# A change to a kernel

A Trainium2 kernel in Tile. Each change is traced through the code before it is run; then its result is given, and at the end why.

## The inputs

From the reference program:

~~~python
kernel_name = 'mk_flamingo_gated_d1_seqx_r4_399f49'
~~~

The reference program's inputs, by name, type and shape:

~~~text
x: float32 [8, 512, 256]
ctx_768: float32 [8, 1024, 192]
mask_BxS_bf1: bool [8, 512]
mask_BxS2_bf1: bool [8, 1024]
g_xattn: float32 [1]
g_ffn: float32 [1]
L0_xattn_Wq: float32 [256, 128]
L0_xattn_Wk: float32 [192, 128]
L0_xattn_Wv: float32 [192, 256]
L0_xattn_W_film_in: float32 [256, 512]
L0_xattn_b_film_in: float32 [512]
L0_xattn_W_film_out: float32 [256, 512]
L0_xattn_b_film_out: float32 [512]
L0_xattn_g_norm_in: float32 [256]
L0_xattn_b_norm_in: float32 [256]
L0_xattn_g_norm_out: float32 [256]
L0_xattn_b_norm_out: float32 [256]
L0_xattn_g_ffn: float32 [256]
L0_xattn_b_ffn: float32 [256]
L0_xattn_W1: float32 [256, 1024]
L0_xattn_b1: float32 [1024]
L0_xattn_W2: float32 [1024, 256]
L0_xattn_b2: float32 [256]
L0_xattn_log_dt: float32 [256]
L0_xattn_A_re: float32 [256, 64]
L0_xattn_A_im: float32 [256, 64]
L0_xattn_C_re: float32 [256, 64]
L0_xattn_C_im: float32 [256, 64]
L0_xattn_D_skip: float32 [256]
L0_xattn_mod_gate: float32 []
L0_ffn_gate_w: float32 [256, 8]
L0_ffn_sh_gate: float32 [256, 512]
L0_ffn_sh_up: float32 [256, 512]
L0_ffn_sh_down: float32 [512, 256]
L0_ffn_rt_gate: float32 [8, 256, 512]
L0_ffn_rt_up: float32 [8, 256, 512]
L0_ffn_rt_down: float32 [8, 512, 256]
~~~

## The kernel

This version passes the check below. Parts that the changes do not touch are left out, as marked.

~~~python
import math
from functools import partial
from contextlib import ExitStack
import numpy as np
import concourse.bass as bass
import concourse.tile as tile
from concourse import mybir
from concourse.masks import make_identity
from concourse._compat import with_exitstack
F32 = mybir.dt.float32
BF16 = mybir.dt.bfloat16
U8 = mybir.dt.uint8
U32 = mybir.dt.uint32
I32 = mybir.dt.int32
AF = mybir.ActivationFunctionType
ALU = mybir.AluOpType
AX = mybir.AxisListType
PSUM = bass.MemoryType.PSUM
P = 128
EPS = 1e-5
NEG = -1e30
TAKEN = -3e38
EPS32 = 2.0 ** -23
MAGIC = 12582912.0
PI_IN = 3.1415925
C1 = 6.28125
C2 = 2.0 * math.pi - C1
NA, NCC = 16, 32
DC = 32
HOP = {"PE": 0.28, "DVE": 0.15, "ACT": 0.22, "POOL": 0.18, "SP": 0.1, "DMA": 0.1}
TABLES = {"Exp": "e", "Tanh": "e", "Gelu": "g", "Silu": "s", "Sin": "t"}
class Op:
    __slots__ = ("i", "eng", "fn", "cost", "lat", "table", "acc", "succ", "npred", "est", "tiles", "end", "start", "what", "k")
class Plan:
    def __init__(self, nc):
        self.nc = nc
        self.ops = []
        self.noting = False
        self.lead = 0
        self.seen = {}
        self.tiles = {}
        self.queues = {}
    def engine(self, name, real):
        plan = self
        class Proxy:
            def __getattr__(self, method):
                f = getattr(real, method)
                def call(*args, **kw):
                    if not plan.noting:
                        return f(*args, **kw)
                    plan.note(name, method, partial(f, *args, **kw), args, kw)
                return call
        return Proxy()
# ... lines 54 to 64 left out
        row = 1
        for n in list(t.shape)[1:]:
            row *= n
        p0, lo = divmod(ap.offset, row)
# ... lines 69 to 104 left out
    def note_dma(self, eng, fn, out, ins, whole=False):
        if not self.noting:
            return fn()
        op = Op()
        op.eng, op.fn, op.table, op.cost = eng, fn, None, 0.9
        op.what = ("dma", out.tensor.name if hasattr(out, "tensor") else out.name)
        op.lat = 2.9 + self.width(out) * P * 4 / WIRE
        self.add(op, ins, [out], whole)
# ... lines 113 to 147 left out
    def width(v):
        n = 1
        for k in list(v.shape)[1:]:
            n *= k
        return n
    def add(self, op, ins, outs, whole=False):
# ... lines 154 to 157 left out
        for writes, aps in ((False, ins), (True, outs)):
            for ap in aps:
# ... lines 160 to 174 left out
                else:
                    rs.append((p0, p1, lo, hi, op.i))
                meta = getattr(t, "tag_meta", None)
                if meta is not None:
# ... lines 179 to 190 left out
    def order(self):
# ... lines 192 to 194 left out
        wire = 0.0
        left = {t: len(v[1]) for t, v in self.tiles.items()}
        last = {t: 0.0 for t in self.tiles}
        slots = {}
# ... lines 199 to 203 left out
        def offer(op):
            op.npred -= 1
            if op.npred == 0:
                avail[op.eng].append(op)
        for op in ops:
            op.npred += 1 + len(op.tiles)
        def grant(q):
            s = slots[id(q)]
            while s and q[2] < len(q[1]):
                t = q[1][q[2]]
                q[2] += 1
                at = min(s)
                s.remove(at)
                for i in self.tiles[t][1]:
                    ops[i].est = max(ops[i].est, at)
                    offer(ops[i])
# ... lines 220 to 224 left out
        while len(done) < total:
# ... lines 226 to 263 left out
            for t in o.tiles:
                left[t] -= 1
                last[t] = max(last[t], fin)
                if left[t] == 0:
                    q = self.tiles[t][0]
                    slots[id(q)].append(last[t] + 0.15)
# ... lines 270 to 273 left out
    def ahead(self, gen, lead):
        while True:
            self.lead = lead
            end = next(gen, StopIteration) is StopIteration
            self.lead = 0
            if end:
                return
            yield
    def issue(self, tc):
        self.noting = False
        ET = mybir.EngineType
        with tc.manual_schedule(engines={ET.PE, ET.DVE, ET.Activation, ET.Pool, ET.SP}):
            for o in self.order():
                o.fn()
SLOW = 1.1
SWITCH = 100
WIRE = 350e3
NPREP = 13
LEAD_A, LEAD_P = 0, 0
BETWEEN = 3
def bc(ap, axis, n):
    ap = ap.unsqueeze(axis)
    shape = list(ap.shape)
    shape[axis] = n
    return ap.broadcast_to(shape)
@with_exitstack
def tile_kernel(ctx: ExitStack, tc: tile.TileContext, a: dict, out: bass.AP):
    nc = tc.nc
    x, cx = a["x"], a["ctx_768"]
    B, T, D = x.shape
    G, DV = cx.shape[1:]
    H, DH = 4, 32
    KTOP = 32
    HID = a["L0_xattn_W1"].shape[1]
    NST = a["L0_xattn_A_re"].shape[1]
    NE, _, NI = a["L0_ffn_rt_gate"].shape
    NT, NG, DK = T // P, G // P, DV // 2
    ND, NH, NIC, NF = D // P, HID // P, NI // P, T // P
    L = T // 2
    NL, NFFT = L // P, 2 * L
    SCALE = 1.0 / float(np.sqrt(np.float32(DH)))
    CAP = B * T + P
    DX = D + 1
    NBLK = B * T // P + NE - 1
    FIRST = 1
    TAKE = {b: NF for b in range(FIRST + 1, B - 1)}
    TAKE[FIRST] = NF * (FIRST + 1) - 5
    TAKE[B - 1] = NBLK - 1 - sum(TAKE.values())
    const = ctx.enter_context(tc.tile_pool(name="const", bufs=1))
    wpool = ctx.enter_context(tc.tile_pool(name="wpool", bufs=5))
    pa = ctx.enter_context(tc.tile_pool(name="pa", bufs=1))
    pk = ctx.enter_context(tc.tile_pool(name="pk", bufs=2))
    pq = ctx.enter_context(tc.tile_pool(name="pq", bufs=4))
    pr = ctx.enter_context(tc.tile_pool(name="pr", bufs=1))
    dr = ctx.enter_context(tc.tile_pool(name="dr", bufs=1, space=bass.MemoryType.DRAM))
    ps_sc = ctx.enter_context(tc.tile_pool(name="ps_sc", bufs=1, space=PSUM))
    ps_ac = ctx.enter_context(tc.tile_pool(name="ps_ac", bufs=1, space=PSUM))
    ps_mm = ctx.enter_context(tc.tile_pool(name="ps_mm", bufs=4, space=PSUM))
    ctx.enter_context(nc.allow_non_contiguous_dma(reason="small vectors"))
    plan = Plan(nc)
    V, S, GP, TE, SY = (plan.engine(n, e) for n, e in (
# ... lines 335 to 337 left out
    def bank(name):
        return ps_mm.tile([P, 512], F32, tag="mm", name=name)
    ident = const.tile([P, P], F32, name="ident")
    make_identity(nc, ident)
    ones = const.tile([P, P], F32, name="ones")
    V.memset(ones, 1.0)
    ones16 = const.tile([P, P], BF16, name="ones16")
    V.memset(ones16, 1.0)
    before16 = const.tile([P, P], BF16, name="before16")
    V.memset(before16, 1.0)
    GP.affine_select(before16, before16, pattern=[[1, P]], compare_op=ALU.is_gt, fill=0.0,
                     base=0, channel_multiplier=-1)
    plan.noting = True
    mhalf = const.tile([P, NT], F32, name="mhalf")
    V.memset(mhalf, -0.5)
    alt = const.tile([P, 1], F32, name="alt")
    junk = const.tile([P, G], BF16, name="junk")
    junk2 = const.tile([P, D], BF16, name="junk2")
    def load_x(b, pool, tag):
        t = pool.tile([P, NT, D], F32, tag=tag, name=f"{tag}{b}")
        SY.dma_start(t, x[b].rearrange("(c p) d -> p c d", p=P))
        return t
    def prepare(b, s):
        s.xt = load_x(b, pk, "xt")
        s.cx = pk.tile([P, NG, DV], F32, tag="cx", name=f"cx{b}")
        halves = 2 if b == 0 else 1
        for i in range(halves):
            cs = slice(i * NG // halves, (i + 1) * NG // halves)
            (nc.sync if b else nc.scalar).dma_start(
                s.cx[:, cs], cx[b].rearrange("(c p) d -> p c d", p=P)[:, cs])
        yield
        mu = pk.tile([P, NT], F32, tag="mu", name=f"mu{b}")
        va = pk.tile([P, 3, NT], F32, tag="va", name=f"va{b}")
# ... lines 371 to 382 left out
        GP.tensor_tensor(s.rs2, s.rs2, mhalf, ALU.pow)
        yield
        s.kT = pk.tile([P, G], F32, tag="kT", name=f"kT{b}")
        for q in range(G // 512):
            cT = pa.tile([DK, 2, 512], F32, tag="cT", name=f"cT{b}_{q}")
            for k in range(2):
                p_ = bank(f"pc{b}_{k}_{q}")
                for i in range(4):
                    TE.transpose(p_[:DK, i * P : (i + 1) * P],
                                 s.cx[:, q * 4 + i, k * DK : (k + 1) * DK], ident)
                S.copy(cT[:, k, :], p_[:DK])
            yield
            p_ = bank(f"pk{b}_{q}")
            for k in range(2):
                TE.matmul(p_, wk[:, k, :], cT[:, k, :], start=(k == 0), stop=(k == 1))
            S.copy(s.kT[:, q * 512 : (q + 1) * 512], p_)
        yield
        for t in range(NT):
            S.activation(s.xt[:, t, :], s.xt[:, t, :], AF.Copy, scale=rs[:, t : t + 1])
        xT = pa.tile([P, ND, T], F32, tag="cT", name=f"xT{b}")
        for c in range(ND):
            p_ = bank(f"px{b}_{c}")
            for t in range(NT):
                TE.transpose(p_[:, t * P : (t + 1) * P], s.xt[:, t, c * P : (c + 1) * P], ident)
            S.copy(xT[:, c, :], p_)
        yield
        s.qT = pk.tile([P, T], F32, tag="qT", name=f"qT{b}")
        p_ = bank(f"pq{b}")
        for c in range(ND):
            TE.matmul(p_, wq[:, c, :], xT[:, c, :], start=(c == 0), stop=(c == ND - 1))
        S.copy(s.qT, p_)
        yield
    def masks(b, s):
        vm = pk.tile([P, G], U8, tag="e", name=f"vm{b}")
        S.dma_start(vm, a["mask_BxS2_bf1"][b : b + 1, :].broadcast_to([P, G]))
        s.mb = pk.tile([P, G], BF16, tag="sg", name=f"mb{b}")
        V.tensor_scalar(s.mb, vm, -NEG, NEG, ALU.mult, ALU.add)
        nv = pk.tile([P, 2], F32, tag="mu", name=f"nv{b}")
        V.tensor_reduce(nv[:, 0:1], vm, AX.X, ALU.max)
        V.reciprocal(nv[:, 1:2], nv[:, 0:1])
        s.tw = pk.tile([P, NT], F32, tag="lnrs", name=f"tw{b}")
        V.tensor_mul(nv[:, 0:1], nv[:, 0:1], nv[:, 1:2])
        V.tensor_scalar(s.tw, tmask[:, b * NT : (b + 1) * NT], nv[:, 0:1], None, ALU.mult)
    states = [St() for _ in range(B)]
    for b, s_ in enumerate(states):
        s_.prep = plan.ahead(prepare(b, s_), LEAD_P)
    next(states[0].prep)
    wq = const.tile([P, ND, P], F32, name="wq")
    SY.dma_start(wq, a["L0_xattn_Wq"].rearrange("(c p) n -> p c n", p=P))
    wk = const.tile([DK, 2, P], F32, name="wk")
    SY.dma_start(wk, a["L0_xattn_Wk"].rearrange("(c p) n -> p c n", p=DK))
    tmask = const.tile([P, B * NT], F32, name="tmask")
    mk = const.tile([P, B * (G + T) // P], U8, name="mk")
    cnt = const.tile([P, B * NT * H], F32, name="cnt")
    ftab = const.tile([P, 3, NL, L], F32, name="ftab")
    wf = const.tile([DK + 1, 2, 4 * D], F32, name="wf")
    b2r = const.tile([P, D], BF16, name="b2r")
    gate = const.tile([P, ND, NE], F32, name="gate")
    gout = const.tile([P, D], F32, name="gout")
    bout = const.tile([P, D], F32, name="bout")
    gff = const.tile([P, ND], F32, name="gff")
    bff = const.tile([P, ND], F32, name="bff")
    b1 = const.tile([P, NH], F32, name="b1")
    scal = const.tile([P, 3], F32, name="scal")
    iota8 = const.tile([P, NE], F32, name="iota8")
    iotab = const.tile([P, NBLK], F32, name="iotab")
    iotap = const.tile([P, NBLK], F32, name="iotap")
    capse = const.tile([P, NE], F32, name="capse")
    blim = const.tile([P, 2, NBLK], F32, name="blim")
    tid = const.tile([P, B * NT], I32, name="tid")
    xtab = dr.tile([NE * CAP + P, DX], F32, name="xtab")
    cum = const.tile([P, NT + 1, NE], BF16, name="cum")
    pdone = const.tile([P, NE], F32, name="pdone")
    pre = const.tile([P, 4, 2 * NE], F32, name="pre")
    base = const.tile([P, NE + 1], F32, name="base")
    blk = {b: const.tile([P, 2, n], I32, name=f"blk{b}") for b, n in TAKE.items()}
    few = const.tile([P, 1], F32, name="few")
    free = const.tile([P, NE], I32, name="free")
    for t_ in (cum, pdone, pre):
        GP.memset(t_, 0.0)
    GP.memset(base, float(1 << 20))
    GP.memset(blim[:, 0], float(NE - 1))
    GP.memset(blim[:, 1], float(NE * CAP))
    kf = [const.tile([P, NL, 3, D], F32, name=f"kf{i}") for i in range(2)]
    def row(v, n):
        return v.rearrange("(o d) -> o d", o=1).broadcast_to([n, v.shape[0]])
    def ln_stats(src, name):
        st = pk.tile([P, NT, 6], F32, tag="lnst", name=f"st_{name}")
        mv = pk.tile([P, NT, 2], F32, tag="lnmv", name=f"mv_{name}")
        rs = pk.tile([P, NT], F32, tag="lnrs", name=f"rs_{name}")
        ms = pk.tile([P, NT], F32, tag="lnms", name=f"ms_{name}")
# ... lines 474 to 481 left out
    def normalise(dst, src, rs, ms):
        for t in range(NT):
            S.activation(dst[:, t, :], src[:, t, :], AF.Identity, bias=ms[:, t : t + 1],
                         scale=rs[:, t : t + 1])
    def transposed(src, tag, name, g=None, b=None):
        t_ = pr.tile([P, ND, T], F32, tag=tag, name=name)
        for c in range(ND):
            p_ = bank(f"{name}_p{c}")
            for t in range(NT):
                TE.transpose(p_[:, t * P : (t + 1) * P], src[:, t, c * P : (c + 1) * P], ident)
            if g is None:
                S.copy(t_[:, c, :], p_)
            else:
                S.activation(t_[:, c, :], p_, AF.Identity, bias=b[:, c : c + 1], scale=g[:, c : c + 1])
        return t_
    def spectrum(src, f, r, name):
        p_ = bank(name)
        blocks = src.rearrange("p (b c) d -> p c b d", b=2)
        for c in range(NL):
            TE.matmul(p_, ftab[:, r, c, f * P : (f + 1) * P], blocks[:, c],
                      start=(c == 0), stop=(c == NL - 1))
        return p_.rearrange("p (b d) -> p b d", b=2)
    def setup():
        q = SY
        us = pr.tile([P, 8, D], F32, tag="yf", name="us")
        raws = pr.tile([P, 4, D], F32, tag="xe", name="raws")
        ats = pr.tile([P, 4, D], F32, tag="hT", name="ats")
        dds = pr.tile([P, 4, D], F32, tag="xr", name="dds")
        q.dma_start(alt, a["alt"].rearrange("(p o) -> p o", o=1))
        ld = us[:, 6, :]
        q.dma_start(ld, row(a["L0_xattn_log_dt"], P))
        for i, n in enumerate(("A_re", "A_im", "C_re", "C_im")):
            r = raws[:, i, :].rearrange("p (c h n) -> p c h n", c=ND, h=2)
            for h in range(2):
                q.dma_start(r[:, :, h, :], a["L0_xattn_" + n].rearrange("(c p) n -> p c n", p=P))
        q.dma_start(scal[:, 0:1], row(a["L0_xattn_mod_gate"], P))
        q.dma_start(scal[:, 1:2], row(a["g_xattn"], P))
        q.dma_start(scal[:, 2:3], row(a["g_ffn"], P))
        wv = pk.tile([DK, 2, D], F32, tag="ga", name="wv")
        q.dma_start(wv, a["L0_xattn_Wv"].rearrange("(c p) n -> p c n", p=DK))
        film_w = [wtile(n, a["L0_xattn_W_" + n]) for n in ("film_in", "film_out")]
        q.dma_start(wf[DK : DK + 1, 0, : 2 * D], row(a["L0_xattn_b_film_in"], 1))
        q.dma_start(wf[DK : DK + 1, 0, 2 * D :], row(a["L0_xattn_b_film_out"], 1))
        b2 = pk.tile([1, D], F32, tag="mn", name="b2")
        q.dma_start(b2, row(a["L0_xattn_b2"], 1))
        gin = pk.tile([DK + 1, 2, D], F32, tag="sg", name="gin")
        q.dma_start(gin[:, 0], row(a["L0_xattn_g_norm_in"], DK + 1))
        q.dma_start(gin[:, 1], row(a["L0_xattn_b_norm_in"], DK + 1))
        ft = a["ftab"].rearrange("(c p two) r f -> p two r c f", p=P, two=2)
        for i, r in enumerate((0, 1, 1)):
            SY.dma_start(ftab[:, i], ft[:, 0, r, :NL, :L])
        altc = a["alt"].rearrange("(p o) -> p o", o=1)
        altr = a["alt"].rearrange("(o p) -> o p", o=1)
        for c in range(NL):
            SY.dma_start(ftab[:, 1, c, 0:1], altc)
            SY.dma_start(ftab[0:1, 2, 0, c * P : (c + 1) * P], altr)
        q.dma_start(gout, row(a["L0_xattn_g_norm_out"], P))
        q.dma_start(bout, row(a["L0_xattn_b_norm_out"], P))
        q.dma_start(gff, a["L0_xattn_g_ffn"].rearrange("(c p) -> p c", p=P))
        q.dma_start(bff, a["L0_xattn_b_ffn"].rearrange("(c p) -> p c", p=P))
        q.dma_start(b1, a["L0_xattn_b1"].rearrange("(c p) -> p c", p=P))
        q.dma_start(gate, a["L0_ffn_gate_w"].rearrange("(c p) e -> p c e", p=P))
        dskip = const.tile([1, D], F32, name="dskip")
        q.dma_start(dskip, row(a["L0_xattn_D_skip"], 1))
        for m, k, n in ((a["mask_BxS2_bf1"], 0, B * G // P), (a["mask_BxS_bf1"], B * G // P, B * T // P)):
            q.dma_start(mk[:, k : k + n], m.rearrange("b (q g) -> (b q) g", g=n))
        zrow = pk.tile([P, DX], F32, tag="xb", name="zrow")
        GP.memset(zrow, 0.0)
        GP.memset(zrow[:, D : D + 1].bitcast(I32), 1 << 20)
        q.dma_start(xtab[NE * CAP :, :], zrow)
        yield
        io = const.tile([P, NBLK], I32, name="io")
        GP.iota(io, pattern=[[1, NBLK]], base=0, channel_multiplier=0)
        ioc = const.tile([P, NBLK], F32, name="ioc")
        GP.tensor_copy(ioc, io)
        ioa = const.tile([P, NA], F32, name="ioa")
        GP.tensor_scalar(ioa, ioc[:, :NA], float(NCC), None, ALU.mult)
        GP.tensor_copy(iota8, ioc[:, :NE])
        GP.tensor_scalar(iotap, ioc, float(P), None, ALU.mult)
        GP.tensor_scalar(capse, iota8, float(CAP), None, ALU.mult)
        GP.tensor_copy(iotab, ioc)
        GP.iota(tid, pattern=[[P, B * NT]], base=0, channel_multiplier=1)
        S.activation(scal[:, 1:3], scal[:, 1:3], AF.Tanh)
        p_ = bank("p_wv")
        for c in range(ND):
            for k in range(2):
                TE.transpose(p_[:, c * DV + k * DK : c * DV + (k + 1) * DK],
                             wv[:, k, c * P : (c + 1) * P], ident[:DK, :DK])
        wvT = pk.tile([P, ND, DV], F32, tag="t2", name="wvT")
        S.copy(wvT.rearrange("p c v -> p (c v)"), p_[:, : ND * DV])
        for i, w in enumerate(film_w):
            for k in range(2):
                p_ = bank(f"p_wf{i}_{k}")
                for c in range(ND):
                    TE.matmul(p_[:DK], wvT[:, c, k * DK : (k + 1) * DK], w[:, c, :],
                              start=(c == 0), stop=(c == ND - 1))
                V.tensor_scalar(wf[:DK, k, i * 2 * D : (i + 1) * 2 * D], p_[:DK],
                                scal[:DK, 0:1], 1.0 / H, ALU.mult, ALU.mult)
            r_ = wf[DK : DK + 1, 0, i * 2 * D : (i + 1) * 2 * D]
            g_ = scal[DK : DK + 1, 0:1]
            V.tensor_scalar(r_[:, :D], r_[:, :D], g_, 1.0, ALU.mult, ALU.add)
            V.tensor_scalar(r_[:, D:], r_[:, D:], g_, None, ALU.mult)
        for k, n in enumerate((DK + 1, DK)):
            sc_, sh_ = wf[:n, k, :D], wf[:n, k, D : 2 * D]
            t_ = pk.tile([DK + 1, D], F32, tag="ga", name=f"gb{k}")
            GP.tensor_mul(t_[:n], sc_, gin[:n, 1])
            GP.tensor_add(sh_, sh_, t_[:n])
            GP.tensor_mul(sc_, sc_, gin[:n, 0])
        GP.memset(b2r, 0.0)
        b3 = pk.tile([1, 3, D], BF16, tag="sg", name="b3")
        for i in range(3):
            GP.tensor_copy(b3[:, i, :], b2)
            GP.tensor_sub(b2, b2, b3[:, i, :])
        q.dma_start(b2r[0:3, :], b3)
        for t_ in (gout, bout):
            GP.tensor_scalar(t_, t_, scal[:, 1:2], None, ALU.mult)
        yield
        kx, rx, px, dt = (us[:, i, :] for i in range(4))
        V.tensor_scalar(kx, ld, 1.0 / math.log(2.0), MAGIC, ALU.mult, ALU.add)
        V.tensor_scalar(kx, kx, MAGIC, None, ALU.subtract)
        V.tensor_scalar(kx, kx, -126.0, 127.0, ALU.max, ALU.min)
        V.scalar_tensor_tensor(rx, kx, -0.693359375, ld, ALU.mult, ALU.add)
        V.scalar_tensor_tensor(rx, kx, 2.12194440e-4, rx, ALU.mult, ALU.add)
        V.tensor_scalar(px, rx, 1.0 / 5040, None, ALU.mult)
        for k in (720, 120, 24, 6, 2, 1):
            V.scalar_tensor_tensor(px, px, 1.0 / k, rx, ALU.add, ALU.mult)
        two = us[:, 4, :]
        V.tensor_scalar(two.bitcast(I32), kx, 127.0, 8388608.0, ALU.add, ALU.mult)
        V.scalar_tensor_tensor(dt, px, 1.0, two, ALU.add, ALU.mult)
        yield
        at = {}
        for i, n in enumerate(("A_re", "A_im", "C_re", "C_im")):
            p_ = bank("p_" + n)
            for c in range(ND):
                TE.transpose(p_[:, c * P : (c + 1) * P],
                             raws[:, i, c * P : (c + 1) * P], ident)
            t_ = ats[:, i, :]
            S.copy(t_, p_[:, :D])
            at[n] = t_
        ar, ai, cr, ci = (at[n] for n in ("A_re", "A_im", "C_re", "C_im"))
        dr, di, uu, vv = (dds[:, i, :] for i in range(4))
        V.tensor_mul(dr, ar, dt)
        V.tensor_mul(di, ai, dt)
        def reduced(r, th, k):
            V.tensor_scalar(k, th, 1.0 / (2.0 * math.pi), MAGIC, ALU.mult, ALU.add)
            V.tensor_scalar(k, k, MAGIC, None, ALU.subtract)
            V.scalar_tensor_tensor(r, k, -C1, th, ALU.mult, ALU.add)
            V.scalar_tensor_tensor(r, k, -C2, r, ALU.mult, ALU.add)
            V.tensor_scalar(r, r, PI_IN, -PI_IN, ALU.min, ALU.max)
        def small(tag):
            return us[:, int(tag[1]), :]
        th, e1, w0 = small("u0"), small("u1"), small("u2")
        S.activation(th, dr, AF.Tanh, scale=0.5)
        V.tensor_scalar(w0, th, -1.0, 1.0, ALU.mult, ALU.add)
        V.reciprocal(w0, w0)
# ... lines 637 to 640 left out
        S.activation(hs, rd, AF.Sin, scale=0.5)
# ... lines 642 to 666 left out
        V.tensor_mul(dci, dci, a2)
        lo, hi = slice(0, NST), slice(NST, 2 * NST)
        tn = us[:, 2, :]
        V.tensor_scalar(tn, di, 1.0 / (2.0 * math.pi), None, ALU.mult)
        hpi = const.tile([P, 1], F32, name="hpi")
        V.memset(hpi, math.pi / 2)
        V.tensor_scalar(uu[lo], dcr[lo], 2.0, None, ALU.mult)
        V.tensor_scalar(uu[hi], dci[hi], -2.0, None, ALU.mult)
        V.tensor_scalar(vv[lo], dci[lo], -2.0, None, ALU.mult)
        V.tensor_scalar(vv[hi], dcr[hi], -2.0, None, ALU.mult)
        yield
        ktime = pr.tile([P, NF, D], F32, tag="xm", name="ktime")
        for s in range(D // DC):
            ds = slice(s * DC, (s + 1) * DC)
            def big(pool, tag, n, name):
                return pool.tile([P, DC * n], F32, tag=tag, name=f"{name}{s}").rearrange(
                    "p (d n) -> p d n", n=n)
            ta, tk, tp = big(pk, "ga", NA, "ta"), big(pk, "sg", NA, "tk"), big(pk, "t2", NA, "tp")
            GP.tensor_mul(ta, bc(tn[:, ds], 2, NA), bc(ioa, 1, DC))
            GP.tensor_mul(tp, bc(dr[:, ds], 2, NA), bc(ioa, 1, DC))
# ... lines 687 to 700 left out
            V.tensor_sub(qa, qa, qk)
            S.activation(qk[lo], qa[lo], AF.Abs)
            S.activation(qk[lo], qk[lo], AF.Sin, bias=hpi[lo], scale=-2.0 * PI_IN)
            S.activation(qk[hi], qa[hi], AF.Sin, scale=2.0 * PI_IN)
            S.activation(qq, qq, AF.Exp)
            V.tensor_mul(qq, qq, qk)
            pz = bank(f"pz{s}")
            for d in range(DC):
                TE.matmul(pz[:NCC, d * NA : (d + 1) * NA], qq[:, d, :], tp[:, d, :],
                          start=True, stop=True)
            z = pz[:NCC].rearrange("p (d t j) -> p j t d", t=NF, j=NA // NF)
            for j in range(NA // NF):
                S.copy(ktime[j * NCC : (j + 1) * NCC, :, ds], z[:, j])
            yield
        V.tensor_add(ktime[0:1, 0, :], ktime[0:1, 0, :], dskip)
        cf = const.tile([P, NL], F32, name="cf")
        V.memset(cf, 2.0 / NFFT)
        V.memset(cf[0:1, 0:1], 1.0 / NFFT)
        for f in range(NL):
            for r in range(2):
                p3 = spectrum(ktime, f, r, f"pf{f}_{r}")
# ... lines 722 to 724 left out
                V.tensor_scalar(k1, p3[:, 1], c_, None, ALU.mult)
                V.scalar_tensor_tensor(k1, k0, alt, k1, ALU.mult, ALU.add)
            for k in kf:
                V.tensor_copy(k[:, f, 2, :], k[:, f, 0, :])
        for k in kf:
            V.tensor_copy(k[0:1, 0, 2, :], k[0:1, 0, 1, :])
            V.memset(k[0:1, 0, 1, :], 0.0)
        yield
    def weighted(b, s, t, acc):
        aT = pa.tile([P, NG, P], F32, tag="aT", name=f"aT{b}_{t}")
        for q in range(NG // 4):
            p_ = bank(f"pa{b}_{t}_{q}")
            for i in range(4):
                g = 4 * q + i
                TE.transpose(p_[:, i * P : (i + 1) * P], acc[:, g * P : (g + 1) * P], ident)
            S.copy(aT[:, 4 * q : 4 * q + 4, :].rearrange("p g t -> p (g t)"), p_)
        p_ = bank(f"pu{b}_{t}")
        for k in range(2):
            for g in range(NG):
                TE.matmul(p_[:DK, k * P : (k + 1) * P], s.cx[:, g, k * DK : (k + 1) * DK],
                          aT[:, g, :], start=(g == 0), stop=(g == NG - 1))
        S.copy(s.uT[:DK, :, t * P : (t + 1) * P],
               p_[:DK, : 2 * P].rearrange("p (k t) -> p k t", k=2))
    def scores(b, s, t, h0):
        n = f"{b}_{t}_{h0}"
        sc = [pq.tile([P, G], F32, tag="s", name=f"sc{n}_{i}") for i in range(2)]
        for q in range(G // 512):
            qs = slice(q * 512, (q + 1) * 512)
            pS = []
            for i in range(2):
                hp = slice((h0 + i) * DH, (h0 + i + 1) * DH)
                pS.append(ps_sc.tile([P, 512], F32, tag="sc", name=f"pS{n}_{i}_{q}", bufs=2))
                TE.matmul(pS[i], s.qT[hp, t * P : (t + 1) * P], s.kT[hp, qs], start=True, stop=True)
            for i in range(2):
                S.copy(sc[i][:, qs], pS[i])
        return sc
    def attention(states):
# ... lines 762 to 764 left out
        for k, (b, t, h0) in enumerate(steps):
            s, sc = states[b], ahead
            if k + 1 < len(steps):
                b_, t_, h_ = steps[k + 1]
                for _ in states[b_].prep:
                    pass
                ahead = scores(b_, states[b_], t_, h_)
            if (t, h0) == (0, 0):
                s.uT = pk.tile([DK + 1, 2, T], F32, tag="uT", name=f"uT{b}")
                GP.memset(s.uT[DK : DK + 1, 0, :], 1.0)
            if h0 == 0:
                acc = pk.tile([P, G], F32, tag="acc", name=f"acc{b}_{t}")
            n = f"{b}_{t}_{h0}"
            top = pk.tile([P, 2, KTOP + 8], F32, tag="top", name="top" + n)
            sm = pk.tile([P, 5, 2], F32, tag="sm", name="sm" + n)
            nm, nb, na, su, ri = (sm[:, k_, :] for k_ in range(5))
            e_, mn = [], []
            for i in range(2):
                m_ = pk.tile([P, 2, G // 2], F32, tag="mn", name=f"mn{n}_{i}")
                mn.append(m_)
                lo, hi = sc[i][:, : G // 2], sc[i][:, G // 2 :]
                V.tensor_tensor(m_[:, 0], lo, hi, ALU.max)
                mi = m_.bitcast(I32)
                GP.tensor_tensor(mi[:, 1], lo.bitcast(I32), hi.bitcast(I32), ALU.add)
                GP.tensor_tensor(mi[:, 1], mi[:, 1], mi[:, 0], ALU.subtract)
            for i in range(2):
                for r in range(KTOP // 8):
                    t8 = top[:, i, r * 8 : r * 8 + 8]
                    src = mn[i][:, 0] if r == 0 else left
                    V.max(t8, src)
                    if r == 0:
                        S.activation(nm[:, i : i + 1], t8[:, 0:1], AF.Copy, scale=-SCALE)
                        left = pk.tile([P, G // 2], F32, tag="left", name=f"left{n}_{i}")
                    if r < KTOP // 8 - 1:
                        V.match_replace(left, t8, src, TAKEN)
                e_.append(pk.tile([P, G], F32, tag="e", name=f"e{n}_{i}"))
                S.activation(e_[i], sc[i], AF.Exp, bias=nm[:, i : i + 1], scale=SCALE)
                if i == 0:
                    yield
                    if behind is not None:
                        behind()
                        behind = None
            for i in range(2):
                V.max(top[:, i, KTOP:], mn[i][:, 1])
            t8 = pk.tile([P, 2, 8], F32, tag="t8", name="t8" + n)
            for i in range(2):
# ... lines 811 to 826 left out
            if h0 + 2 == H:
                behind = partial(weighted, b, s, t, acc)
            yield
        behind()
    def attention_masked(b, s):
        s.uT = pk.tile([DK + 1, 2, T], F32, tag="uT", name=f"uT{b}")
        GP.memset(s.uT[DK : DK + 1, 0, :], 1.0)
        for t in range(NT):
            acc = pk.tile([P, G], F32, tag="acc", name=f"acc{b}_{t}")
            for h in range(H):
# ... lines 837 to 839 left out
                sc = pq.tile([P, G], F32, tag="s", name="sc" + n)
                for q in range(G // 512):
                    qs = slice(q * 512, (q + 1) * 512)
                    pS = ps_sc.tile([P, 512], F32, tag="sc", name=f"pS{n}_{q}", bufs=2)
                    TE.matmul(pS, s.qT[hp, t * P : (t + 1) * P], s.kT[hp, qs],
                              start=True, stop=False)
                    TE.matmul(pS, ones16[h1, :], s.mb[h1, qs], start=False, stop=True)
                    S.copy(sc[:, qs], pS)
                wk_ = pk.tile([P, G], F32, tag="e", name="wk" + n)
                top = pk.tile([P, KTOP], F32, tag="top", name="top" + n)
                sm = pk.tile([P, 4], F32, tag="sm", name="sm" + n)
# ... lines 851 to 867 left out
    def film(i, s, t, name):
        p_ = bank(name)
        for k, n in enumerate((DK + 1, DK)):
            TE.matmul(p_, s.uT[:n, k, t * P : (t + 1) * P], wf[:n, k, i * 2 * D : (i + 1) * 2 * D],
                      start=(k == 0), stop=(k == 1))
        return p_
    def wtile(name, ap, pool=wpool, tag="w"):
        t_ = pool.tile([P, 1024], F32, tag=tag, name=name)
        k = ap.shape[0] // P
        t3 = t_.rearrange("p (c n) -> p c n", c=k)
        SY.dma_start(t3, ap.rearrange("(c p) n -> p c n", p=P))
        return t3
    def shared(b):
        return [wtile(f"sh_{n}{b}", a["L0_ffn_sh_" + n]) for n in ("gate", "up", "down")]
    def add_to(acc, i, n, lhs, rhs):
        for t in range(NT):
            TE.matmul(acc[:, t, :], lhs(t), rhs, start=(i == 0 and t % 2 == 0),
                      stop=(i == n - 1), skip_group_check=True)
    def cols(ga, t):
        return ga[:, t * P : (t + 1) * P]
    def mixed(b, s):
        xm = pr.tile([P, NT, D], F32, tag="xm", name=f"xm{b}")
        for t in range(NT):
# ... lines 891 to 893 left out
            V.tensor_add(xm[:, t, :], xm[:, t, :], p_[:, D:])
            yield
        yf = pr.tile([P, NL, 2, 2, D], F32, tag="yf", name=f"yf{b}")
        for f in range(NL):
            re, im = (spectrum(xm, f, r, f"pxf{b}_{f}_{r}") for r in range(2))
            y = yf[:, f]
            t2 = pk.tile([P, 2, 2, D], F32, tag="t2", name=f"t2_{b}_{f}")
            t3 = pk.tile([P, 2, 2, D], F32, tag="t3", name=f"t3_{b}_{f}", bufs=1)
            V.tensor_mul(y, bc(re, 1, 2), bc(kf[0][:, f, 0:2], 2, 2))
            V.tensor_mul(t3[:, 0], bc(re[:, 0], 1, 2), kf[1][:, f, 0:2])
            V.tensor_mul(t2, bc(im, 1, 2), bc(kf[0][:, f, 1:3], 2, 2))
            V.tensor_mul(t3[:, 1], bc(im[:, 0], 1, 2), kf[1][:, f, 1:3])
            GP.tensor_add(y[:, :, 1], y[:, :, 1], t3[:, 0])
            GP.tensor_sub(y[:, 0], y[:, 0], t2[:, 0])
            GP.tensor_add(y[:, 1], y[:, 1], t2[:, 1])
            GP.tensor_sub(y[:, 0, 1], y[:, 0, 1], t3[:, 1, 0])
            GP.tensor_add(y[:, 1, 1], y[:, 1, 1], t3[:, 1, 1])
            yield
        xr = s.xr = pr.tile([P, NT, D], F32, tag="xr", name=f"xr{b}")
        for c in range(NL):
            p_ = bank(f"py{b}_{c}")
            steps = [(f, r) for f in range(NL) for r in range(2)]
            for i, (f, r) in enumerate(steps):
                TE.matmul(p_, ftab[:, 2 * r, f, c * P : (c + 1) * P], yf[:, f, r].rearrange("p b d -> p (b d)"),
                          start=(i == 0), stop=(i == len(steps) - 1))
            S.copy(xr.rearrange("p (b c) d -> p c b d", b=2)[:, c], p_.rearrange("p (b d) -> p b d", b=2))
            for t in (c, NL + c):
                p_ = film(1, s, t, f"pfo{b}_{t}")
                V.tensor_mul(xr[:, t, :], xr[:, t, :], p_[:, :D])
                V.tensor_add(xr[:, t, :], xr[:, t, :], p_[:, D:])
                GP.tensor_add(xr[:, t, :], xr[:, t, :], s.xt[:, t, :])
            yield
    def after_mix(b, s, between=()):
        xr = s.xr
        w1 = [wtile(f"w1_{b}_{c}", a["L0_xattn_W1"][c * P : (c + 1) * P, :]) for c in range(ND)]
        w2 = [wtile(f"w2_{b}_{c}", a["L0_xattn_W2"][c * 512 : (c + 1) * 512, :]) for c in range(NH // 4)]
        xo = load_x(b, pa, "xo")
        clear = cleared() if b == B - 1 else None
        rs, ms = ln_stats(xr, f"c{b}")
        hh = pr.tile([P, NT, D], F32, tag="xm", name=f"hh{b}")
        normalise(hh, xr, rs, ms)
        hT = transposed(hh, "hT", f"hT{b}", gff, bff)
        acc = ps_ac.tile([P, NT, D], F32, tag="ac", name=f"am{b}")
        for k in range(NH):
            p_ = bank(f"pm{b}_{k}")
            for c in range(ND):
                TE.matmul(p_, w1[c][:, 0, k * P : (k + 1) * P], hT[:, c, :],
                          start=(c == 0), stop=(c == ND - 1))
            ga = pk.tile([P, T], F32, tag="ga", name=f"ga{b}_{k}")
            S.activation(ga, p_, AF.Gelu, bias=b1[:, k : k + 1])
            add_to(acc, k, NH + 1, lambda t: ga[:, t * P : (t + 1) * P], w2[k // 4][:, k % 4, :])
            if clear is not None:
                clear(k)
            if k % 2:
                yield
        add_to(acc, NH, NH + 1, lambda t: ones16, b2r)
        for _ in between:
            yield
        ew = shared(b)
        V.tensor_add(xr, xr, acc)
        rs, ms = ln_stats(xr, f"d{b}")
        normalise(xr, xr, rs, ms)
        for t in range(NT):
            GP.tensor_mul(xr[:, t, :], xr[:, t, :], gout)
            GP.tensor_add(xo[:, t, :], xo[:, t, :], bout)
            GP.tensor_add(xr[:, t, :], xr[:, t, :], xo[:, t, :])
        yield
        rs, ms = ln_stats(xr, f"e{b}")
        hx = pr.tile([P, NT, DX], F32, tag="xm", name=f"hd{b}")
# ... lines 963 to 965 left out
        hdT = transposed(hd, "hT", f"hdT{b}")
        pg = bank(f"pg{b}")
        for t in range(NT):
            for c in range(ND):
                TE.matmul(pg[:, t * NE : (t + 1) * NE], hdT[:, c, t * P : (t + 1) * P], gate[:, c, :],
                          start=(c == 0), stop=(c == ND - 1))
        lg = pk.tile([P, NT, NE], F32, tag="lg", name=f"lg{b}", bufs=1)
        V.tensor_copy(lg, pg[:, : NT * NE].rearrange("p (t e) -> p t e", e=NE))
        mx = pk.tile([P, NT, 8], F32, tag="mx", name=f"mx{b}", bufs=1)
        ix = pk.tile([P, NT, 8], U32, tag="ix", name=f"ix{b}", bufs=1)
# ... lines 976 to 978 left out
        fx = pk.tile([P, NT], F32, tag="fx", name=f"fx{b}", bufs=1)
        V.tensor_copy(fx, ix[:, :, 0])
        sg_ = pk.tile([P, NT], F32, tag="sg_", name=f"sgm{b}", bufs=1)
# ... lines 982 to 984 left out
        oh = pk.tile([P, NT, NE], BF16, tag="oh", name=f"oh{b}", bufs=1)
        cu = cum
        V.tensor_tensor(oh, bc(iota8, 1, NT), bc(fx, 2, NE), ALU.is_equal)
        for t in range(NT):
            V.tensor_add(cu[:, t + 1, :], cu[:, t, :], oh[:, t, :])
        pw = bank(f"pw{b}")
        oh2 = oh.rearrange("p t e -> p (t e)")
        TE.matmul(pw[:, : NT * NE], before16, oh2, start=True, stop=False)
        TE.matmul(pw[:, : NT * NE], ones16, cu[:, :NT, :].rearrange("p t e -> p (t e)"),
                  start=False, stop=True)
        rk = pk.tile([P, NT, NE], F32, tag="rk", name=f"rk{b}", bufs=1)
        V.tensor_mul(rk, pw[:, : NT * NE].rearrange("p (t e) -> p t e", e=NE), oh)
        rn = pk.tile([P, 2, NT], F32, tag="rn", name=f"rn{b}", bufs=1)
        V.tensor_reduce(rn[:, 0], rk, AX.X, ALU.add)
        V.scalar_tensor_tensor(rn[:, 1], fx, float(CAP), rn[:, 0], ALU.mult, ALU.add)
        ix_ = pk.tile([P, NT], I32, tag="ix_", name=f"row{b}")
# ... lines 1001 to 1007 left out
        if b in TAKE and not general:
            blocks_of(blk[b], TAKE[b], b == B - 1)
        yield
        acc = ps_ac.tile([P, NT, D], F32, tag="ac", name=f"ae{b}")
        wg, wu, wd = ew
        late = None
        for i in range(NIC):
            isl = slice(i * P, (i + 1) * P)
            p1, p2 = bank(f"p1_{b}_{i}"), bank(f"p2_{b}_{i}")
            for p_, w in ((p1, wg), (p2, wu)):
                for c in range(ND):
                    TE.matmul(p_, w[:, c, isl], hdT[:, c, :], start=(c == 0), stop=(c == ND - 1))
            sg = pk.tile([P, T], F32, tag="sg", name=f"sg{b}_{i}")
            S.activation(sg, p1, AF.Silu)
            ga = pk.tile([P, T], F32, tag="ga", name=f"ge{b}_{i}")
            V.tensor_mul(ga, sg, p2)
            if late is not None:
                late()
            late = partial(add_to, acc, i, NIC, partial(cols, ga), wd[:, i, :])
            if i % 2:
                yield
        late()
        V.scalar_tensor_tensor(xr, acc, scal[:, 2:3], xr, ALU.mult, ALU.add)
        SY.dma_start(out[b].rearrange("(c p) d -> p c d", p=P), xr)
        yield
    def blocks_of(to, n, all_):
        pc = bank(f"pcnt_{to.name}")
        TE.matmul(pc[:, :NE], ones16, cum[:, NT, :], start=True, stop=True)
        w_ = pk.tile([P, 3, NE], F32, tag="bw", name=f"bw_{to.name}", bufs=1)
# ... lines 1037 to 1051 left out
        cm = pk.tile([P, 2, n, NE], F32, tag="t2", name=f"cm_{to.name}")
        V.tensor_tensor(cm[:, 0], bc(iotab[:, :n], 2, NE), bc(en, 1, n), ALU.is_ge)
        V.tensor_mul(cm[:, 1], cm[:, 0], bc(di, 1, n))
        rd = pk.tile([P, 2, n], F32, tag="rd", name=f"rd_{to.name}", bufs=1)
# ... lines 1056 to 1058 left out
    def cleared():
# ... lines 1060 to 1063 left out
        zt = pk.tile([P, n, DX], F32, tag="cx", name="zt")
        GP.memset(zt, 0.0)
        GP.memset(zt[:, :, D:].bitcast(I32), 1 << 20)
        def put(e):
            r = nc.sync.value_load(free[0:1, e : e + 1], min_val=e * CAP, max_val=e * CAP + B * T - T)
            nc.sync.dma_start(xtab[bass.ds(r, n * P), :].rearrange("(p n) d -> p n d", n=n), zt)
        def clear(e):
            plan.note_dma("SP", partial(put, e), xtab[: n * P, :].rearrange("(p n) d -> p n d", n=n),
                          [zt, free], True)
        return clear
    orows = out.rearrange("b t d -> (b t) d")
    def rows_of(bl, i, n, tag="xb"):
        xb = pk.tile([P, DX], F32, tag=tag, name=f"xb{n}")
        def load():
            r = nc.sync.value_load(bl[0:1, 1, i : i + 1], min_val=0, max_val=NE * CAP)
            nc.sync.dma_start(xb, xtab[bass.ds(r, P), :])
        plan.note_dma("SP", load, xb, [bl, xtab])
        return xb
    def block(bl, i, n, xb=None):
        if xb is None:
            xb = rows_of(bl, i, n)
        def load_w(w, m):
            e = nc.sync.value_load(bl[0:1, 0, i : i + 1], min_val=0, max_val=NE - 1)
            ap = a["L0_ffn_rt_" + m][bass.ds(e, 1)].rearrange("o k n -> (o k) n")
            nc.sync.dma_start(w, ap.rearrange("(c p) n -> p c n", p=P))
        room = ((pq, "s"), (pk, "e"), (pk, "acc")) if attended else ((wpool, "w"),) * 3
        ws = []
        for m, k, (pool, tag) in zip(("gate", "up", "down"), (ND, ND, NIC), room):
            t_ = pool.tile([P, 1024], F32, tag=tag, name=f"rt_{m}{n}")
# ... lines 1093 to 1095 left out
        to = pk.tile([P, 1], I32, tag="to", name=f"to{n}", bufs=3)
        GP.tensor_copy(to, xb[:, D : D + 1].bitcast(I32))
        p_ = bank(f"pxb{n}")
        for c in range(ND):
            TE.transpose(p_[:, c * P : (c + 1) * P], xb[:, c * P : (c + 1) * P], ident)
        xT = pk.tile([P, ND, P], F32, tag="xbT", name=f"xbT{n}")
        S.copy(xT.rearrange("p c t -> p (c t)"), p_[:, : ND * P])
        p1, p2 = bank(f"pg{n}"), bank(f"pu{n}")
        for p_, w in ((p1, wg), (p2, wu)):
# ... lines 1105 to 1108 left out
        sg = pk.tile([P, T], F32, tag="sg", name=f"sgr{n}")
        S.activation(sg, p1, AF.Silu)
        ga = pk.tile([P, T], F32, tag="ga", name=f"ger{n}")
        V.tensor_mul(ga, sg, p2)
        def down():
            py = (ps_sc.tile([P, 512], F32, tag="sc", name=f"pyr{n}", bufs=2) if attended
                  else bank(f"pyr{n}"))
            for k in range(NIC):
                TE.matmul(py[:, :D], ga[:, k * P : (k + 1) * P], wd[:, k, :],
                          start=(k == 0), stop=(k == NIC - 1))
            yb = pk.tile([P, D], F32, tag="yb", name=f"yb{n}")
            S.activation(yb, py[:, :D], AF.Copy, scale=scal[:, 2:3])
            GP.indirect_dma_start(out=orows, out_offset=bass.IndirectOffsetOnAxis(ap=to, axis=0),
                                  in_=yb, in_offset=None, bounds_check=B * T - 1, oob_is_err=False,
                                  compute_op=ALU.add)
        return down
    def routed(b, i0, i1, rows=None):
        late = None
        for i in range(i0, i1):
            now = block(blk[b], i, f"{b}_{i}", rows and rows[i])
            if late is not None:
                late()
            late = now
            if i + 1 == i1:
                late()
            yield
    def beside(*parts):
        live = [[g, n, 0] for g, n in parts]
        while live:
            one = min(live, key=lambda x: x[2] / x[1])
            if next(one[0], StopIteration) is StopIteration:
                live.remove(one)
            one[2] += 1
            yield
    def together(*parts):
        for _ in beside(*parts):
            pass
    def chain(gens):
        for g in gens:
            yield from g
    def some(g, n):
        for _ in range(n):
            if next(g, StopIteration) is StopIteration:
                return
            yield
    n_att, n_mix, n_mlp, n_set, n_prep = NT * H, 8, 10, 6 + D // DC, NPREP
    attended = general = False
    for _ in states[0].prep:
# ... lines 1157 to 1177 left out
    for _ in att:
# ... lines 1179 to 1183 left out
    ok = const.tile([P, 4], F32, name="ok")
# ... lines 1185 to 1189 left out
    p_ = bank("p_ok")
    TE.matmul(p_[0:1, 0:1], ok[:, 2:3], ones[:, 0:1], start=True, stop=True)
    oki = const.tile([1, 1], I32, name="oki")
    V.tensor_copy(oki, p_[0:1, 0:1])
    rows_ok = nc.values_load(oki[0:1, 0:1], min_val=0, max_val=P)
    with tc.If(rows_ok < P):
        tm8 = pk.tile([B * NT, P], U8, tag="xb", name="tm8")
        SY.dma_start(tm8, a["mask_BxS_bf1"].rearrange("b (c p) -> (b c) p", p=P))
        tmf = pk.tile([B * NT, P], F32, tag="xbT", name="tmf")
# ... lines 1199 to 1202 left out
        for t_ in (cum, pdone):
# ... lines 1204 to 1212 left out
        blks = const.tile([P, 2, NBLK], I32, name="blks")
# ... lines 1214 to 1217 left out
_INS = [
# ... lines 1219 to 1224 left out
def _tables(t):
    k = np.outer(np.arange(t), np.arange(t)) % (2 * t)
    w = k * (np.pi / t)
    alt = np.where(np.arange(P) % 2, -1.0, 1.0)
    return {"ftab": np.stack([np.cos(w), -np.sin(w)], 1).astype(np.float32), "alt": alt.astype(np.float32)}
def kernel(**inputs):
# ... lines 1231 to 1241 left out
    for n, v in given.items():
        arrays[f"in_{n}_dram"] = v
        args[n] = nc.dram_tensor(f"in_{n}_dram", v.shape, mybir.dt.from_np(v.dtype), kind="ExternalInput").ap()
    o = nc.dram_tensor("out_0_dram", shape, F32, kind="ExternalOutput").ap()
# ... lines 1246 to 1250 left out
~~~

## The check

Each version is built for the chip and then run in the instruction-level simulator with its race detector on. The run must end, and the outputs must be finite and agree with the reference within bounds. A version can fail by a data race, a semaphore race, a deadlock, NaN or inf, wrong values, a read of memory that it has not written, or a refusal by the build. The simulator fills memory that was never written with NaN and refuses most reads of bytes that still belong to an earlier tile. Tile gives a tile its slot at its first write; tiles of one tag take their slots in the order in which the code first writes them, while other ready work may be reordered; a deadlock over slots is found when the kernel is built.

## Change 1, to the kernel above

~~~diff
--- before.py
+++ after.py
@@ -514,37 +514,6 @@
             r = raws[:, i, :].rearrange("p (c h n) -> p c h n", c=ND, h=2)
             for h in range(2):
                 q.dma_start(r[:, :, h, :], a["L0_xattn_" + n].rearrange("(c p) n -> p c n", p=P))
-        q.dma_start(scal[:, 0:1], row(a["L0_xattn_mod_gate"], P))
-        q.dma_start(scal[:, 1:2], row(a["g_xattn"], P))
-        q.dma_start(scal[:, 2:3], row(a["g_ffn"], P))
-        wv = pk.tile([DK, 2, D], F32, tag="ga", name="wv")
-        q.dma_start(wv, a["L0_xattn_Wv"].rearrange("(c p) n -> p c n", p=DK))
-        film_w = [wtile(n, a["L0_xattn_W_" + n]) for n in ("film_in", "film_out")]
-        q.dma_start(wf[DK : DK + 1, 0, : 2 * D], row(a["L0_xattn_b_film_in"], 1))
-        q.dma_start(wf[DK : DK + 1, 0, 2 * D :], row(a["L0_xattn_b_film_out"], 1))
-        b2 = pk.tile([1, D], F32, tag="mn", name="b2")
-        q.dma_start(b2, row(a["L0_xattn_b2"], 1))
-        gin = pk.tile([DK + 1, 2, D], F32, tag="sg", name="gin")
-        q.dma_start(gin[:, 0], row(a["L0_xattn_g_norm_in"], DK + 1))
-        q.dma_start(gin[:, 1], row(a["L0_xattn_b_norm_in"], DK + 1))
-        ft = a["ftab"].rearrange("(c p two) r f -> p two r c f", p=P, two=2)
-        for i, r in enumerate((0, 1, 1)):
-            SY.dma_start(ftab[:, i], ft[:, 0, r, :NL, :L])
-        altc = a["alt"].rearrange("(p o) -> p o", o=1)
-        altr = a["alt"].rearrange("(o p) -> o p", o=1)
-        for c in range(NL):
-            SY.dma_start(ftab[:, 1, c, 0:1], altc)
-            SY.dma_start(ftab[0:1, 2, 0, c * P : (c + 1) * P], altr)
-        q.dma_start(gout, row(a["L0_xattn_g_norm_out"], P))
-        q.dma_start(bout, row(a["L0_xattn_b_norm_out"], P))
-        q.dma_start(gff, a["L0_xattn_g_ffn"].rearrange("(c p) -> p c", p=P))
-        q.dma_start(bff, a["L0_xattn_b_ffn"].rearrange("(c p) -> p c", p=P))
-        q.dma_start(b1, a["L0_xattn_b1"].rearrange("(c p) -> p c", p=P))
-        q.dma_start(gate, a["L0_ffn_gate_w"].rearrange("(c p) e -> p c e", p=P))
-        dskip = const.tile([1, D], F32, name="dskip")
-        q.dma_start(dskip, row(a["L0_xattn_D_skip"], 1))
-        for m, k, n in ((a["mask_BxS2_bf1"], 0, B * G // P), (a["mask_BxS_bf1"], B * G // P, B * T // P)):
-            q.dma_start(mk[:, k : k + n], m.rearrange("b (q g) -> (b q) g", g=n))
         zrow = pk.tile([P, DX], F32, tag="xb", name="zrow")
         GP.memset(zrow, 0.0)
         GP.memset(zrow[:, D : D + 1].bitcast(I32), 1 << 20)
@@ -561,41 +530,6 @@
         GP.tensor_scalar(capse, iota8, float(CAP), None, ALU.mult)
         GP.tensor_copy(iotab, ioc)
         GP.iota(tid, pattern=[[P, B * NT]], base=0, channel_multiplier=1)
-        S.activation(scal[:, 1:3], scal[:, 1:3], AF.Tanh)
-        p_ = bank("p_wv")
-        for c in range(ND):
-            for k in range(2):
-                TE.transpose(p_[:, c * DV + k * DK : c * DV + (k + 1) * DK],
-                             wv[:, k, c * P : (c + 1) * P], ident[:DK, :DK])
-        wvT = pk.tile([P, ND, DV], F32, tag="t2", name="wvT")
-        S.copy(wvT.rearrange("p c v -> p (c v)"), p_[:, : ND * DV])
-        for i, w in enumerate(film_w):
-            for k in range(2):
-                p_ = bank(f"p_wf{i}_{k}")
-                for c in range(ND):
-                    TE.matmul(p_[:DK], wvT[:, c, k * DK : (k + 1) * DK], w[:, c, :],
-                              start=(c == 0), stop=(c == ND - 1))
-                V.tensor_scalar(wf[:DK, k, i * 2 * D : (i + 1) * 2 * D], p_[:DK],
-                                scal[:DK, 0:1], 1.0 / H, ALU.mult, ALU.mult)
-            r_ = wf[DK : DK + 1, 0, i * 2 * D : (i + 1) * 2 * D]
-            g_ = scal[DK : DK + 1, 0:1]
-            V.tensor_scalar(r_[:, :D], r_[:, :D], g_, 1.0, ALU.mult, ALU.add)
-            V.tensor_scalar(r_[:, D:], r_[:, D:], g_, None, ALU.mult)
-        for k, n in enumerate((DK + 1, DK)):
-            sc_, sh_ = wf[:n, k, :D], wf[:n, k, D : 2 * D]
-            t_ = pk.tile([DK + 1, D], F32, tag="ga", name=f"gb{k}")
-            GP.tensor_mul(t_[:n], sc_, gin[:n, 1])
-            GP.tensor_add(sh_, sh_, t_[:n])
-            GP.tensor_mul(sc_, sc_, gin[:n, 0])
-        GP.memset(b2r, 0.0)
-        b3 = pk.tile([1, 3, D], BF16, tag="sg", name="b3")
-        for i in range(3):
-            GP.tensor_copy(b3[:, i, :], b2)
-            GP.tensor_sub(b2, b2, b3[:, i, :])
-        q.dma_start(b2r[0:3, :], b3)
-        for t_ in (gout, bout):
-            GP.tensor_scalar(t_, t_, scal[:, 1:2], None, ALU.mult)
-        yield
         kx, rx, px, dt = (us[:, i, :] for i in range(4))
         V.tensor_scalar(kx, ld, 1.0 / math.log(2.0), MAGIC, ALU.mult, ALU.add)
         V.tensor_scalar(kx, kx, MAGIC, None, ALU.subtract)
@@ -712,6 +646,77 @@
             for j in range(NA // NF):
                 S.copy(ktime[j * NCC : (j + 1) * NCC, :, ds], z[:, j])
             yield
+        q.dma_start(scal[:, 0:1], row(a["L0_xattn_mod_gate"], P))
+        q.dma_start(scal[:, 1:2], row(a["g_xattn"], P))
+        q.dma_start(scal[:, 2:3], row(a["g_ffn"], P))
+        wv = pk.tile([DK, 2, D], F32, tag="ga", name="wv")
+        q.dma_start(wv, a["L0_xattn_Wv"].rearrange("(c p) n -> p c n", p=DK))
+        film_w = [wtile(n, a["L0_xattn_W_" + n]) for n in ("film_in", "film_out")]
+        q.dma_start(wf[DK : DK + 1, 0, : 2 * D], row(a["L0_xattn_b_film_in"], 1))
+        q.dma_start(wf[DK : DK + 1, 0, 2 * D :], row(a["L0_xattn_b_film_out"], 1))
+        b2 = pk.tile([1, D], F32, tag="mn", name="b2")
+        q.dma_start(b2, row(a["L0_xattn_b2"], 1))
+        gin = pk.tile([DK + 1, 2, D], F32, tag="sg", name="gin")
+        q.dma_start(gin[:, 0], row(a["L0_xattn_g_norm_in"], DK + 1))
+        q.dma_start(gin[:, 1], row(a["L0_xattn_b_norm_in"], DK + 1))
+        ft = a["ftab"].rearrange("(c p two) r f -> p two r c f", p=P, two=2)
+        for i, r in enumerate((0, 1, 1)):
+            SY.dma_start(ftab[:, i], ft[:, 0, r, :NL, :L])
+        altc = a["alt"].rearrange("(p o) -> p o", o=1)
+        altr = a["alt"].rearrange("(o p) -> o p", o=1)
+        for c in range(NL):
+            SY.dma_start(ftab[:, 1, c, 0:1], altc)
+            SY.dma_start(ftab[0:1, 2, 0, c * P : (c + 1) * P], altr)
+        q.dma_start(gout, row(a["L0_xattn_g_norm_out"], P))
+        q.dma_start(bout, row(a["L0_xattn_b_norm_out"], P))
+        q.dma_start(gate, a["L0_ffn_gate_w"].rearrange("(c p) e -> p c e", p=P))
+        for m, k, n in ((a["mask_BxS2_bf1"], 0, B * G // P), (a["mask_BxS_bf1"], B * G // P, B * T // P)):
+            q.dma_start(mk[:, k : k + n], m.rearrange("b (q g) -> (b q) g", g=n))
+        S.activation(scal[:, 1:3], scal[:, 1:3], AF.Tanh)
+        p_ = bank("p_wv")
+        for c in range(ND):
+            for k in range(2):
+                TE.transpose(p_[:, c * DV + k * DK : c * DV + (k + 1) * DK],
+                             wv[:, k, c * P : (c + 1) * P], ident[:DK, :DK])
+        wvT = pk.tile([P, ND, DV], F32, tag="t2", name="wvT")
+        S.copy(wvT.rearrange("p c v -> p (c v)"), p_[:, : ND * DV])
+        for i, w in enumerate(film_w):
+            for k in range(2):
+                p_ = bank(f"p_wf{i}_{k}")
+                for c in range(ND):
+                    TE.matmul(p_[:DK], wvT[:, c, k * DK : (k + 1) * DK], w[:, c, :],
+                              start=(c == 0), stop=(c == ND - 1))
+                V.tensor_scalar(wf[:DK, k, i * 2 * D : (i + 1) * 2 * D], p_[:DK],
+                                scal[:DK, 0:1], 1.0 / H, ALU.mult, ALU.mult)
+            r_ = wf[DK : DK + 1, 0, i * 2 * D : (i + 1) * 2 * D]
+            g_ = scal[DK : DK + 1, 0:1]
+            V.tensor_scalar(r_[:, :D], r_[:, :D], g_, 1.0, ALU.mult, ALU.add)
+            V.tensor_scalar(r_[:, D:], r_[:, D:], g_, None, ALU.mult)
+        for k, n in enumerate((DK + 1, DK)):
+            sc_, sh_ = wf[:n, k, :D], wf[:n, k, D : 2 * D]
+            t_ = pk.tile([DK + 1, D], F32, tag="ga", name=f"gb{k}")
+            GP.tensor_mul(t_[:n], sc_, gin[:n, 1])
+            GP.tensor_add(sh_, sh_, t_[:n])
+            GP.tensor_mul(sc_, sc_, gin[:n, 0])
+        GP.memset(b2r, 0.0)
+        b3 = pk.tile([1, 3, D], BF16, tag="sg", name="b3")
+        for i in range(3):
+            GP.tensor_copy(b3[:, i, :], b2)
+            GP.tensor_sub(b2, b2, b3[:, i, :])
+        q.dma_start(b2r[0:3, :], b3)
+        for t_ in (gout, bout):
+            GP.tensor_scalar(t_, t_, scal[:, 1:2], None, ALU.mult)
+        vt = pk.tile([2 * ND + NH, P], F32, tag="left", name="vt")
+        for i, (n, v) in enumerate((("b1", NH), ("g_ffn", ND), ("b_ffn", ND))):
+            lo = (0, NH, NH + ND)[i]
+            q.dma_start(vt[lo : lo + v, :], a["L0_xattn_" + n].rearrange("(c p) -> c p", p=P))
+        p_ = bank("p_vec")
+        TE.transpose(p_[:, : 2 * ND + NH], vt, ident[: 2 * ND + NH, : 2 * ND + NH])
+        for v, lo, n in ((b1, 0, NH), (gff, NH, ND), (bff, NH + ND, ND)):
+            V.tensor_copy(v, p_[:, lo : lo + n])
+        yield
+        dskip = const.tile([1, D], F32, name="dskip")
+        q.dma_start(dskip, row(a["L0_xattn_D_skip"], 1))
         V.tensor_add(ktime[0:1, 0, :], ktime[0:1, 0, :], dskip)
         cf = const.tile([P, NL], F32, name="cf")
         V.memset(cf, 2.0 / NFFT)
~~~

### Trace

1. The diff, hunk by hunk.
   - Hunk 1 removes from the head of `setup` the loads of `scal`, `wv` (pk "ga"), `film_w` (wpool "w"), the bias rows of `wf`, `b2` ("mn"), `gin` ("sg"), `ftab`, `gout`, `bout`, `gff`, `bff`, `b1`, `gate`, `dskip` and `mk`.
   - Hunk 2 removes the Tanh on `scal`, the `p_wv`/`p_wf` products, the `wf` scaling, `b3`/`b2r`, and one `yield`.
   - Hunk 3 puts these after the `ktime` loop. `gff`, `bff` and `b1` now come through a new `vt` ("left") and bank `p_vec`. One `yield` follows, then `dskip`.

2. Does the early code still read a moved buffer? The log-dt stage reads `ld`, which is `us[:, 6, :]`; its DMA stays. The A/C transposes read `raws` and `ident`, both still written. `hpi`, `ioa`, `tn` and `dr` are written inside retained code. `alt` keeps its first DMA. The stages whose text is left out (637-640, 642-666, 687-700) cannot be judged.

3. Does `ktime` need `ftab` or `dskip` earlier? The printed loop multiplies `qq` and `tp` into `pz` and copies to `ktime`; no `ftab` appears. `spectrum(ktime, ...)` reads `ftab` afterwards, behind its three plane loads and the `altc`/`altr` patches, still in the old relative order. `dskip` is loaded directly before its `V.tensor_add`.

4. Shapes of the new path. `wf` holds 4*D and a film bank uses 2*D = 512, so D = 256 and ND = 2. A `w1` tile holds 1024 floats of one 128-row chunk, so HID = 1024 and NH = 8. `vt` is [12, 128]. The loop gives `lo` = 0, 8, 10 with lengths 8, 2, 2, covering rows 0-7, 8-9 and 10-11. All 12 rows are written before the transpose.

5. Is the transpose legal and right? Input [12, 128] with `ident[:12, :12]` gives [128, 12] in `p_vec`, fp32 throughout, within one bank. Column c of `b1` is `vt[c, p]`, that is element c*128+p, as the old "(c p) -> p c" load gave. Copies take columns 0-7, 8-9 and 10-11. VectorE reads PSUM and writes SBUF, which the Trainium skill's PSUM page permits.

6. Rebinding: `lo` changes from a slice to an integer. Its last printed slice uses are `qa[lo]`, `qk[lo]` and `hpi[lo]` inside the `ktime` loop, which precedes. Afterwards the printed code uses `cf`, `k0`, `k1` and `kf`; lines 722-724 are left out. `n`, `v` and `k` are loop names that later loops bind again.

7. Can "mn" with two slots deadlock? Attention fills both slots, yields after i == 0, and still has `V.max(top[:, i, KTOP:], mn[i][:, 1])` to come. If `b2` is noted at that yield, it waits for `mn[0]`. The `V.max` still to come touches only `top` and `mn`; nothing there reads `b2`, `b3` or `b2r`. The next step's `mn` waits for `b2`, whose three GpSimd subtractions need its DMA and `b3`. `b3` ("sg") follows `tk` and `gin`, neither fed by attention. No cycle.

8. Can "left" close one? The sequence at that yield is left_0, `vt`, left_1. left_0 has its last `V.max` before the yield. `vt` ends at its transpose, which needs a bank after `p_wf`; those banks end on VectorE writes to `wf` from `scal`. None of these waits for `b2` or left_1, so left_1 gets a slot.

9. The other tags: "ga" runs ta, `wv`, gb0, gb1; "t2" runs tp, `wvT`; "sg" runs tk, `gin`, `b3`. Each older tile's last read is noted before the newer one needs its place. `film_w` takes two of five "w" slots and is released by `p_wf`. No tile grows, as `vt` at 512 bytes per partition fits a G/2-float "left" tile.

10. Are the late products ready for readers? `mixed` reads `wf`, `after_mix` reads `b1`, `gff`, `gate` and `b2r`, and the mask test at `ok` comes near the end. `mixed` already reads `kf`, written after the new place. Its film reads come earlier than its `kf` reads, so interleaving `mixed` with the tail of `setup` would matter; lines 1157-1177, which drive the generators, are left out. The yield total of `setup` is unchanged.

11. Forecast: no fault follows from the printed lines. The riskiest new access is the `vt` transpose into `p_vec`, closed by the three DMAs covering all 12 rows. The remaining doubt is the unseen driver order for `wf`. The version is expected to pass.

Verdict before the run: it passes the check (chance of passing: 83 in 100).

### Result

The version passed the check. It also gave the right result on a Trainium2 chip.

## Why change 1 passed

A near version read memory that it had not written, or went out of bounds:

~~~text
RuntimeError: Attempt to read data for sbuf tensor gout_113 (id: 25) accessed memory that's uninitialized
~~~

From that version to this one:

~~~diff
--- before.py
+++ after.py
@@ -660,4 +660,14 @@
         q.dma_start(gin[:, 0], row(a["L0_xattn_g_norm_in"], DK + 1))
         q.dma_start(gin[:, 1], row(a["L0_xattn_b_norm_in"], DK + 1))
+        ft = a["ftab"].rearrange("(c p two) r f -> p two r c f", p=P, two=2)
+        for i, r in enumerate((0, 1, 1)):
+            SY.dma_start(ftab[:, i], ft[:, 0, r, :NL, :L])
+        altc = a["alt"].rearrange("(p o) -> p o", o=1)
+        altr = a["alt"].rearrange("(o p) -> o p", o=1)
+        for c in range(NL):
+            SY.dma_start(ftab[:, 1, c, 0:1], altc)
+            SY.dma_start(ftab[0:1, 2, 0, c * P : (c + 1) * P], altr)
+        q.dma_start(gout, row(a["L0_xattn_g_norm_out"], P))
+        q.dma_start(bout, row(a["L0_xattn_b_norm_out"], P))
         q.dma_start(gate, a["L0_ffn_gate_w"].rearrange("(c p) e -> p c e", p=P))
         for m, k, n in ((a["mask_BxS2_bf1"], 0, B * G // P), (a["mask_BxS_bf1"], B * G // P, B * T // P)):
@@ -708,14 +718,4 @@
         dskip = const.tile([1, D], F32, name="dskip")
         q.dma_start(dskip, row(a["L0_xattn_D_skip"], 1))
-        ft = a["ftab"].rearrange("(c p two) r f -> p two r c f", p=P, two=2)
-        for i, r in enumerate((0, 1, 1)):
-            SY.dma_start(ftab[:, i], ft[:, 0, r, :NL, :L])
-        altc = a["alt"].rearrange("(p o) -> p o", o=1)
-        altr = a["alt"].rearrange("(o p) -> o p", o=1)
-        for c in range(NL):
-            SY.dma_start(ftab[:, 1, c, 0:1], altc)
-            SY.dma_start(ftab[0:1, 2, 0, c * P : (c + 1) * P], altr)
-        q.dma_start(gout, row(a["L0_xattn_g_norm_out"], P))
-        q.dma_start(bout, row(a["L0_xattn_b_norm_out"], P))
         V.tensor_add(ktime[0:1, 0, :], ktime[0:1, 0, :], dskip)
         cf = const.tile([P, NL], F32, name="cf")
~~~

The change could most easily have broken where a moved load is separated from the compute that consumes it. `gout` and `bout` are scaled in place by `GP.tensor_scalar(t_, t_, scal[:, 1:2], None, ALU.mult)`. That line moved behind the `ktime` loop, and `q.dma_start(gout, row(a["L0_xattn_g_norm_out"], P))` and its `bout` twin moved with it and stand above it. So the tile holds the loaded row before the scaling reads it.

The near version had those two loads below, after the `dskip` load, while the scaling already stood above them. Its message, an uninitialized read of `gout_113`, names exactly that tile; the message names no instruction, but the scaling is the only printed reader of `gout` in `setup`, and it stood above the load. Dependencies follow the order in which the code notes the operations, so a load noted later cannot feed an earlier read. The rule comes from the code and the message.

The other moved readers keep the same order: `ftab` is loaded and patched before `spectrum(ktime, f, r, f"pf{f}_{r}")`, `scal` before its Tanh, `dskip` before its add, and the three `vt` loads cover rows 0 to 11 before the transpose.

The trace in hindsight. The forecast was right. Steps 3 to 5 closed most write-before-read questions, for `ftab`, `dskip` and `vt`. The trace never followed `gout` and `bout` from their loads to the in-place scaling, the very spot where the near version failed; step 1 only listed them among the removed loads. Step 10 named readers `wf`, `b1`, `gff`, `gate` and `b2r`, also without that pair.

Recounted: D = 256, ND = 2, NH = 8, and `vt` rows 0-7, 8-9, 10-11.

The pass settles the slot questions of steps 7 to 9 and the doubt about `wf` in step 10. Step 10 leaned on the left-out driver lines 1157-1177, and steps 2 and 6 on other left-out lines.

To carry over. When a setup block is moved, pair each tile scaled in place, such as `gout` and `bout`, with its load, and check that the load is still written above the scaling.
